# A change to a kernel

A Trainium2 kernel in raw Bass. Each change is traced through the code before it is run; then its result is given, and at the end why.

## The inputs

From the reference program:

~~~python
kernel_name = 'mk_prb_d1_jaxref_r8_6bbae1'
~~~

The reference program's inputs, by name, type and shape:

~~~text
L0_attn_x: float32 [32, 256, 128]
L0_attn_Wq: float32 [128, 128]
L0_attn_Wk: float32 [128, 128]
L0_attn_Wv: float32 [128, 128]
L0_attn_Wo: float32 [128, 128]
L0_ffn_ln1_w: float32 [128]
L0_ffn_ln1_b: float32 [128]
L0_ffn_in_proj_w: float32 [384, 128]
L0_ffn_in_proj_b: float32 [384]
L0_ffn_out_proj_w: float32 [128, 128]
L0_ffn_out_proj_b: float32 [128]
L0_ffn_ln2_w: float32 [128]
L0_ffn_ln2_b: float32 [128]
L0_ffn_router_w: float32 [8, 128]
L0_ffn_w1: float32 [8, 128, 256]
L0_ffn_w2: float32 [8, 256, 128]
~~~

## The kernel

This version passes the check below. Parts that the changes do not touch are left out, as marked.

~~~python
from contextlib import ExitStack
import concourse.bass as bass
from concourse import mybir
F32 = mybir.dt.float32
BF16 = mybir.dt.bfloat16
F16 = mybir.dt.float16
U32 = mybir.dt.uint32
I32 = mybir.dt.int32
ALU = mybir.AluOpType
ACT = mybir.ActivationFunctionType
AX = mybir.AxisListType
P = 128
NB, NS, E = 32, 256, 128
H = 16
D = E // H
EPS = 1e-5
ST = NS // P
FEAT = D + 1
# ... lines 19 to 22 left out
SHIFT = 3 * FEAT
# ... lines 24 to 29 left out
BLOCK = SLOT + FEAT
VCOLS = SLOT + H * BLOCK
LEAD = 4
PE_AT = dict(half1=0, out=5, merge=7, half0=9, project=13, v=3, shift0=5, x=7, qk=9, shift1=13)
DVE_AT = dict(half1=1, out=5, half0=10, statistics=0, shift1=12, shift0=3)
ACT_AT = dict(shift1=0, copy_out=2, v=3, normalise=5, shift0=6, merged=7, x=7, features=9, output=14)
PE_PV = (6, 11, 15, 2)
TILES = 4
QUAD = 4
SEQ = 32
GPOS = TILES * QUAD
GROUPS = NS // GPOS
TOK = TILES * P
NE, FF = 8, 256
FC = FF // P
MASKED = -1.0e30
H2_TOP, W1_TOP = 2.0 ** 4, 2.0 ** 14
TOPK = 2
COLS = TOPK * TILES
BLK = 512
SUBS = BLK // P
BLOCKS = TOPK * NB * NS // BLK + NE
CAP = NB * NS + BLK
XROWS = NE * (CAP + BLK)
ROWW = E + 1
W2_AT = 2 * FF
# ... lines 56 to 61 stand in the diff
    if not isinstance(b, int):
        return (True,) * 5
    return tuple(0 <= b + d < NB for d in range(-1, 4))
def first_steps(step, before={}):
    for b in range(-3, -1):
        if b in before:
            before[b]()
        step(b, b % 2)
def rest_steps(eng, step):
    for b in range(-1, 3):
        step(b, b % 2)
    with eng.Fori(0, NB // 2 - 4) as i:
        step(2 * i + 3, 1)
        step(2 * i + 4, 0)
    for b in range(NB - 5, NB + 1):
        step(b, b % 2)
def row_head(i):
    return i ^ 1
def leading(b, p, h):
    prev, cur, nxt, prep, norm = present(b)
    if h + LEAD < H:
        return nxt, b + 1, 1 - p, h + LEAD
    return prep, b + 2, p, h + LEAD - H
def group_present(g):
    if not isinstance(g, int):
# ... lines 87 to 99 left out
    def next(self):
        self.count += 1
        return self.count
def attention_and_experts_kernel(nc, x, Wq, Wk, Wv, Wo, ln1_w, ln1_b, in_w_t, in_b, out_w_t, out_b,
                                 ln2_w, ln2_b, router_t, w1, w2, out):
    ctx = ExitStack()
    with ctx:
# ... lines 107 to 115 left out
        bank = [ctx.enter_context(nc.psum_tensor(f"bank{i}", [P, 512], F32)) for i in range(8)]
# ... lines 117 to 120 left out
        quad_scores, seq_bank, head_bank, tail_bank = bank[0:4], bank[4:6], bank[6], bank[7]
# ... lines 122 to 151 left out
        feat = sb("feat", [P, 2, ST * H, FEAT])
# ... lines 153 to 156 left out
        slots = [t[:, :, :, :, 0:SHIFT].rearrange("p a s h (m k) -> p a (s h) m k", k=FEAT) for t in stack]
# ... lines 158 to 170 left out
        out_wT = sb("out_wT", [P, E])
        ob_raw = sb("ob_raw", [P, E])
        ob_row = sb("ob_row", [P, E])
        bv_wide = sb("bv_wide", [P, P])
        ones = sb("ones", [P, P])
        ln1w, ln1b, ln2w, ln2b = (sb(n, [P, 1]) for n in ("ln1w", "ln1b", "ln2w", "ln2b"))
        router = sb("router", [P, NE])
        w1_sb = sb("w1_sb", [P, NE, FF])
# ... lines 179 to 201 left out
        Vexp = sb("Vexp", [P, TILES, H, QUAD, FEAT])
# ... lines 203 to 232 left out
        w1_max = sb("w1_max", [P, 1])
        w1_sum = sb("w1_sum", [P, 1])
# ... lines 235 to 254 left out
        hmid = [[sb(f"hmid{k}_{c}", [P, BLK]) for c in range(FC)] for k in range(2)]
# ... lines 256 to 264 left out
        s_setup = sem("s_setup")
# ... lines 266 to 268 left out
        s_dve = sem("s_dve")
        s_centred = sem("s_centred")
        s_norm_ps = sem("s_norm_ps")
        s_norm = sem("s_norm")
# ... lines 273 to 312 left out
        s_masks = sem("s_masks")
        s_bv_ps = sem("s_bv_ps")
# ... lines 315 to 370 left out
        def _(pool):
# ... lines 372 to 378 left out
            pool.memset(ones[:], 1.0).then_inc(s_ident, 1)
# ... lines 380 to 385 left out
            def attention_scales():
                pool.wait_ge(s_norm, 1)
                pool.tensor_tensor(root[:], norm[:], halves[:], ALU.pow)
                pool.tensor_tensor(unroot[:], norm[:], minus_half[:, 0:2], ALU.pow).then_inc(s_root, 1)
                pool.wait_ge(s_gain, 1)
                pool.tensor_tensor(gain_root[:], gain[:], minus_half[:, 0:1], ALU.pow)
                pool.tensor_tensor(var_scale[:], exp_scale[:], halves[:, 0:1], ALU.pow).then_inc(s_gain_root, 1)
# ... lines 393 to 399 left out
            def features_stack(n, p):
# ... lines 401 to 403 left out
                if isinstance(n, int) and n == 0:
# ... lines 405 to 408 left out
                pool.tensor_tensor(sq[:, :, :, 0:4], sq[:, :, :, 0:4], sq[:, :, :, 4:8],
                                   ALU.add).then_inc(s_pool, 1)
                pool.wait_ge(s_pool, own.next())
                pool.tensor_tensor(sq[:, :, :, 0:2], sq[:, :, :, 0:2], sq[:, :, :, 2:4],
                                   ALU.add).then_inc(s_pool, 1)
                pool.wait_ge(s_pool, own.next())
                pool.tensor_tensor(sq[:, :, :, 0], sq[:, :, :, 0], sq[:, :, :, 1], ALU.add).then_inc(s_pool, 1)
# ... lines 416 to 419 left out
                pool.tensor_copy(parts[p][:, :, 0:FEAT], feat[:].rearrange(flat)).then_inc(s_pool, 1)
# ... lines 421 to 439 left out
                if positive(n):
                    pool.wait_ge(s_h2s, n)
                pool.tensor_tensor(rstd2[:], var2[:], minus_half[:, 0:TILES], ALU.pow).then_inc(s_pool, 1)
                pool.wait_ge(s_pool, own.next())
                pool.tensor_tensor(rbias2[:], minus2[:], rstd2[:], ALU.mult).then_inc(s_rstd2, 1)
            def scatter(n, p, k):
                if k == 0:
                    pool.wait_ge(s_dup, n + 1)
                    pool.wait_ge(s_spot, n + 1)
                    pool.tensor_tensor(spare[:], epsilon[0:1, 0:1], epsilon[0:1, 0:1], ALU.add).then_inc(s_pool, 1)
                    pool.wait_ge(s_pool, own.next())
                for t in range(TILES):
                    j = k * TILES + t
                    pool.indirect_dma_start(token_rows, bass.IndirectOffsetOnAxis(spots[p][:, j:j + 1], 0),
                                            rows[p][:, k, t, :].bitcast(U32), None).then_inc(s_scat[p], 16)
            def add_x(n, p):
                pool.wait_ge(s_xattn, n + 1)
                pool.wait_ge(s_xa[p], n * 32 + (64 - 32 * p))
                if positive(n * 32 - 32 * p):
                    pool.wait_ge(s_accd[p], n * 32 - 32 * p)
                pool.tensor_tensor(acc[p][:], x1[:], xa[p][:], ALU.add).then_inc(s_acc, 1)
            def group_step(g, p):
# ... lines 462 to 467 stand in the diff
                    scales2(g)
                    add_x(g, p)
                if late:
                    scatter(g - 1, 1 - p, 1)
                if ahead:
                    scales(g + 3)
# ... lines 474 to 480 stand in the diff
                        pool.wait_ge(s_yd[k], 16 * ((BLOCKS - k + YBUFS - 1) // YBUFS))
                pool.wait_ge(s_placein[p], n * 8 + (16 - 8 * p))
                if positive(n - 1):
                    pool.wait_ge(s_pr_ps, n - 1)
                pool.tensor_tensor(spare[:], epsilon[0:1, 0:1], epsilon[0:1, 0:1], ALU.add).then_inc(s_pool, 1)
                pool.wait_ge(s_pool, own.next())
                for k in range(TOPK):
                    for st in range(ST):
                        pool.indirect_dma_start(ysel[p][:, k, st, :].bitcast(U32), None, expert_out,
                                                bass.IndirectOffsetOnAxis(place[p][:, st, k:k + 1], 0)
                                                ).then_inc(s_sel[p], 16)
            def add_selected(n, p):
                pool.wait_ge(s_sel[p], n * 32 + (64 - 32 * p))
                pool.tensor_tensor(ysel[p][:, 0], ysel[p][:, 0], ysel[p][:, 1], ALU.add).then_inc(s_ysum, 1)
            def store_blocks():
                pool.wait_ge(s_table, 1)
                for i in range(BLOCKS):
                    at = pool.value_load(table[0:1, 0, i:i + 1], min_val=0, max_val=XROWS - BLK)
                    pool.wait_ge(s_y, i + 1)
                    pool.dma_start(expert_out[bass.ds(at, BLK), :].rearrange("(s p) e -> p s e", p=P),
                                   y_sb[i % YBUFS][:].bitcast(U32)).then_inc(s_yd[i % YBUFS], 16)
            def step(b, p):
# ... lines 503 to 513 left out
            def masks():
                pool.memset(onesb[:], 1.0)
                pool.memset(below[:], 1.0)
                pool.memset(head_mask[:], 1.0).then_inc(s_pool, 1)
                pool.wait_ge(s_pool, own.next())
                pool.affine_select(out=below[:], in_=below[:], compare_op=ALU.is_ge, fill=0.0,
                                   base=-1, pattern=[[1, P]], channel_multiplier=-1)
                pool.affine_select(out=head_mask[:], in_=head_mask[:], compare_op=ALU.is_ge, fill=0.0,
                                   base=0, pattern=[[-D, H]], channel_multiplier=1).then_inc(s_pool, 1)
                pool.wait_ge(s_pool, own.next())
                pool.affine_select(out=head_mask[:], in_=head_mask[:], compare_op=ALU.is_ge, fill=0.0,
                                   base=D - 1, pattern=[[D, H]], channel_multiplier=-1).then_inc(s_pool, 1)
                pool.wait_ge(s_pool, own.next())
                pool.memset(seq_eye[0:SEQ], 0.0).then_inc(s_pool, 1)
                pool.wait_ge(s_pool, own.next())
                pool.affine_select(out=seq_eye[0:SEQ], in_=seq_eye[0:SEQ], compare_op=ALU.not_equal, fill=1.0,
                                   base=0, pattern=[[0, QUAD], [-1, SEQ]], channel_multiplier=1).then_inc(s_pool, 1)
                pool.wait_ge(s_pool, own.next())
                pool.memset(causal[0:SEQ], 0.0).then_inc(s_pool, 1)
                pool.wait_ge(s_pool, own.next())
                pool.affine_select(out=causal[0:SEQ], in_=causal[0:SEQ], compare_op=ALU.is_ge, fill=MASKED,
                                   base=0, pattern=[[0, H], [-1, SEQ]], channel_multiplier=1).then_inc(s_pool, 1)
                pool.wait_ge(s_pool, own.next())
                for e in range(NE):
                    pool.memset(index8[:, :, e:e + 1], float(e))
# ... lines 539 to 544 stand in the diff
                    pool.memset(Vexp[q * SEQ:(q + 1) * SEQ, :, :, q, D:D + 1], 1.0).then_inc(s_vones, 1)
                    pool.wait_ge(s_vones, q + 1)
            run_groups(pool, group_step)
            first_steps(step)
            store_blocks()
            rest_steps(pool, step)
        @block.tensor
        def _(pe):
            def mm(o, l, r, start=True, stop=True):
                return pe.matmul(o, l, r, start=start, stop=stop, skip_group_check=True)
            def half16(m):
                return misc[m][:].bitcast(F16)
            def xn_transposes(n, p):
                pe.wait_ge(s_xn, n + 1)
                if isinstance(n, int) and n == 0:
                    pe.wait_ge(s_spot, GROUPS)
                for st in range(ST):
                    ins = pe.transpose(misc[1][:, st * P:(st + 1) * P], xn[:, st, :], ident[:])
                ins.then_inc(s_xt_ps, 1)
            def project_qk(n, p):
                pe.wait_ge(s_xt, n + 1)
                if isinstance(n, int) and n == 0:
                    pe.wait_ge(s_wqk, 1)
                out = misc[1][:].rearrange("p (a s e) -> p s a e", a=2, s=ST)
                for st in range(ST):
                    ins = mm(out[:, st], xnT[p][:, st * P:(st + 1) * P], wqk[:].rearrange("p a h d -> p a (h d)"))
                ins.then_inc(s_qk_ps, 1)
            def project_v(n, p):
                for st in range(ST):
                    ins = mm(misc[1][:, st * P:(st + 1) * P], xnT[p][:, st * P:(st + 1) * P], wv[:])
                ins.then_inc(s_v_ps, 1)
            def stack_transposes(n, p, k):
                m = half16(0).rearrange("p (a g s t) -> p a g s t", a=2, g=HALF, s=ST)
                if k == 0:
                    pe.wait_ge(s_stack, n + 1)
                    if isinstance(n, int) and n == 0:
# ... lines 581 to 599 left out
            def row_pass(n, p, i, st):
                rows, q = head_rows(row_head(i))
                ins = mm(row_scores[i % 3][:, st * NS:(st + 1) * NS],
# ... lines 603 to 610 left out
            def col_pass(b, p, h, tc):
                rows, q = head_rows(h)
                ins = mm(col_scores[h % 2][:, tc * NS:(tc + 1) * NS],
# ... lines 614 to 616 left out
            def pv(b, p, g):
# ... lines 618 to 621 left out
                for tc in range(ST):
                    for j in range(4):
                        h = 4 * g + j
                        c = SLOT + BLOCK * h - SLOT * side
                        ins = mm(pv_bank[32 * j:32 * j + BLOCK, u * NS:(u + 1) * NS],
# ... lines 627 to 642 left out
            def project_out(b, p):
                if isinstance(b, int) and b == 0:
# ... lines 645 to 648 left out
                for st in range(ST):
                    to = misc[0][:, st * P:(st + 1) * P]
                    mm(to, oT_all[:, st * P:(st + 1) * P], wo[:], stop=False)
                    mm(to, ident[:], base_t[p][:, st], start=False, stop=False)
                    ins = mm(to, ident[:], ysel[p][:, 0, st], start=False)
# ... lines 654 to 660 left out
            def hn_transposes(n):
                pe.wait_ge(s_gxh, n + 1)
                if isinstance(n, int) and n == 0:
# ... lines 664 to 670 left out
            def causal_q(n):
                pe.wait_ge(s_hn, n + 1)
                mm(head_bank[:], in_wT[:, 0:E], hnT[:]).then_inc(s_gq_ps, 1)
            def causal_k(n):
                pe.wait_ge(s_gq, n + 1)
                mm(head_bank[:], in_wT[:, E:2 * E], hnT[:]).then_inc(s_gk_ps, 1)
            def causal_v(n):
                for k in range(2):
                    pe.wait_ge(s_kexp[k], n + 1)
                for t in range(TILES):
                    ins = mm(head_bank[:, t * P:(t + 1) * P], hnT[:, t * P:(t + 1) * P], in_wT[:, 2 * E:3 * E])
                ins.then_inc(s_gv_ps, 1)
            def causal_scores(n):
                for k in range(2):
                    pe.wait_ge(s_kexp[k], n + 1)
                for r in range(QUAD):
                    if positive(n):
                        pe.wait_ge(s_sdiff[r], n)
                    part = slice(r * SEQ, (r + 1) * SEQ)
                    mm(quad_scores[r][:], seq_eye[part].rearrange("k q s -> k (q s)"),
                       causal[part].rearrange("k h t -> k (h t)"), stop=False)
                for t in range(TILES):
                    for q in range(QUAD):
                        c = t * P + q * SEQ
                        for r in range(QUAD):
                            part = slice(r * SEQ, (r + 1) * SEQ)
                            ins = mm(quad_scores[r][q * SEQ:(q + 1) * SEQ, t * P:(t + 1) * P],
                                     gqT[part, c:c + SEQ],
                                     Kexp[part, t * QUAD + q].rearrange("p j t -> p (j t)"), start=False)
                            if t == TILES - 1 and q == QUAD - 1:
                                ins.then_inc(s_sc, 1)
            def causal_pv(n):
                for r in range(QUAD):
                    pe.wait_ge(s_spT[r], n + 1)
                pe.wait_ge(s_vexp, n + 1)
# ... lines 706 to 711 stand in the diff
                        ins = mm(seq_bank[h // 8][t * SEQ:(t + 1) * SEQ, c:c + QUAD * FEAT],
                                 sprobT[:, h // QUAD, QUAD * t + h % QUAD, :],
                                 Vexp[:, t, h].rearrange("p n c -> p (n c)"))
                    if h % 8 == 7:
                        ins.then_inc(s_spv, 1)
            def merged_transposes(n):
                for k in range(2):
                    pe.wait_ge(s_son[k], n + 1)
                if positive(n):
                    pe.wait_ge(s_spot, n)
                else:
                    pe.wait_ge(s_setup, 1)
                for q in range(QUAD):
                    ins = pe.transpose(tail_bank[:, q * P:(q + 1) * P], so_nat[:, q].rearrange("p h d -> p (h d)"),
                                       ident[:])
                ins.then_inc(s_a_ps, 1)
            def causal_out(n):
                pe.wait_ge(s_a, n + 1)
                for t in range(TILES):
                    mm(tail_bank[:, t * P:(t + 1) * P], aT[:, t].rearrange("p n s -> p (n s)"), out_wT[:], stop=False)
                    ins = mm(tail_bank[:, t * P:(t + 1) * P], ident[:], ob_row[:], start=False)
                ins.then_inc(s_pj_ps, 1)
            def h2_transposes(n, p):
                pe.wait_ge(s_h2s, n + 1)
                for t in range(TILES):
                    ins = pe.transpose(tail_bank[:, t * P:(t + 1) * P], rows[p][:, 0, t, 0:E], ident[:])
                ins.then_inc(s_h2_ps, 1)
            def router_logits(n):
                pe.wait_ge(s_h2, n + 1)
                for t in range(TILES):
                    ins = mm(tail_bank[:, t * NE:(t + 1) * NE], hn2T[:, t * P:(t + 1) * P], router[:])
                ins.then_inc(s_lg_ps, 1)
            def ranks(n):
                pe.wait_ge(s_pick, n + 1)
                mm(tail_bank[:, 0:(COLS + 1) * NE], below[:], pick[:].rearrange("p j e -> p (j e)"), stop=False)
                for j in range(COLS):
                    ins = mm(tail_bank[:, (j + 1) * NE:(COLS + 1) * NE].rearrange("p (j e) -> p j e", e=NE), onesb[:],
                             pick[:, j:j + 1, :].broadcast_to([P, COLS - j, NE]), start=False, stop=(j == COLS - 1))
                ins.then_inc(s_rank, 1)
            def group_step(g, p):
# ... lines 752 to 757 stand in the diff
                    causal_pv(g)
                if late:
                    ranks(g - 1)
                if head:
                    causal_scores(g + 1)
                if tail:
                    merged_transposes(g)
                if head:
# ... lines 766 to 797 stand in the diff
                if i >= 2:
                    pe.wait_ge(s_turned, i - 1)
                for st in range(SUBS):
                    ins = pe.transpose(turn_bank[i % 2][:, st * P:(st + 1) * P], xrow[i % XBUFS][:, st, 0:E], ident[:])
                ins.then_inc(s_turn_ps, 1)
            def expert_up(i):
                pe.wait_ge(s_turned, i + 1)
                w, x = wrow[i % XBUFS], turned[i % 2]
                for c in range(FC):
                    if i >= 1:
                        pe.wait_ge(s_mid, FC * (i - 1) + c + 1)
                    hi, lo = slice(c * P, (c + 1) * P), slice(FF + c * P, FF + (c + 1) * P)
                    mm(up_bank[c][:], w[:, lo], x[:, 0, :], stop=False)
                    mm(up_bank[c][:], w[:, hi], x[:, 1, :], start=False, stop=False)
                    mm(up_bank[c][:], w[:, hi], x[:, 0, :], start=False).then_inc(s_up, 1)
            def expert_down(i):
                pe.wait_ge(s_mid, FC * (i + 1))
                if i >= 2:
                    pe.wait_ge(s_y, i - 1)
                w2 = wrow[i % XBUFS][:, W2_AT:BIAS_AT].bitcast(F32)
                for st in range(SUBS):
                    for c in range(FC):
                        ins = mm(down_bank[i % 2][:, st * P:(st + 1) * P], hmid[i % 2][c][:, st * P:(st + 1) * P],
                                 w2[:, c * E:(c + 1) * E], start=(c == 0), stop=(c == FC - 1))
# ... lines 822 to 835 left out
            def step(b, p):
                prev, cur, nxt, prep, norm = present(b)
                for h in range(H):
# ... lines 839 to 848 left out
                    if h == PE_AT["half1"] and nxt:
                        if isinstance(b, int) and b < 2:
# ... lines 851 to 896 left out
                        pv(b - 1, 1 - p, 3)
                    for g in range(3):
                        if h == PE_PV[g] and cur:
                            pv(b, p, g)
            run_groups(pe, group_step)
            first_steps(step)
            blocks()
            rest_steps(pe, step)
        @block.vector
        def _(dve):
            own = Own()
            def attention_setup():
                dve.wait_ge(s_dma_w, 64)
                dve.tensor_reduce(wqk_mean[:], wqk_raw[:].rearrange("p a h d -> p (a h) d"), AX.X, ALU.add).then_inc(s_dve, 1)
                dve.wait_ge(s_dve, own.next())
                dve.tensor_scalar(wqk_mean[:], wqk_mean[:], 1.0 / D, None, ALU.mult).then_inc(s_dve, 1)
                dve.wait_ge(s_dve, own.next())
                dve.tensor_tensor(wqk[:].rearrange("p a h d -> p (a h) d"),
                                  wqk_raw[:].rearrange("p a h d -> p (a h) d"),
                                  wqk_mean[:].unsqueeze(2).broadcast_to([P, 2 * H, D]),
                                  ALU.subtract).then_inc(s_dve, 1)
                dve.wait_ge(s_dve, own.next())
                wqk_flat = wqk[:].rearrange("p a h d -> p (a h d)")
# ... lines 920 to 930 stand in the diff
                dve.tensor_scalar(gain[:], span[:], (D / (D - 1.0)) ** 2, 1.0, ALU.mult, ALU.max).then_inc(s_dve, 1)
# ... lines 932 to 937 stand in the diff
                dve.tensor_scalar(exp_scale[:], exp_scale[:], 1.0 / D, None, ALU.mult).then_inc(s_scales, 1)
                dve.wait_ge(s_scales, 1)
                for a in range(2):
                    ins = dve.tensor_scalar(wqk[:, a], wqk[:, a], feat_scale[:, a:a + 1], None, ALU.mult)
                ins.then_inc(s_wqk, 1)
            def x_statistics(n, p):
                dve.wait_ge(s_x[p], n * 8 + (16 - 8 * p))
                if positive(n):
                    dve.wait_ge(s_xn, n)
                for st in range(ST):
                    ins = dve.bn_stats(stats[:, st, :], x_in[p][:, st, :])
                ins.then_inc(s_dve, 1)
                dve.wait_ge(s_dve, own.next())
                for st in range(ST):
                    ins = dve.bn_aggr(mv[:, st, :], stats[:, st, :])
                ins.then_inc(s_dve, 1)
                dve.wait_ge(s_dve, own.next())
                dve.tensor_scalar(var_x[:], mv[:, :, 1], EPS, None, ALU.add)
                dve.tensor_scalar(minus_mean[:], mv[:, :, 0], -1.0, None, ALU.mult).then_inc(s_var, 1)
            def half_out(n, p, k):
                dve.wait_ge(s_half_ps[k], n + 1)
                if positive(H * (n - 2) + 8 * k + 8):
                    dve.wait_ge(s_col, H * (n - 2) + 8 * k + 8)
# ... lines 961 to 991 left out
            def group_statistics(n, p):
# ... lines 993 to 1003 left out
                dve.tensor_scalar(gt[:, 0], gmv[:, :, 1], EPS, None, ALU.add)
                dve.tensor_scalar(gt[:, 1], gmv[:, :, 1], 1.0 + EPS, EPS * EPS, ALU.mult, ALU.add)
# ... lines 1006 to 1021 left out
            def causal_normalise(n, k):
                dve.wait_ge(s_spv, 2 * n + k + 1)
                src = seq_bank[k][:, 0:8 * QUAD * FEAT].rearrange("p (h n c) -> p n h c", h=8, n=QUAD)
# ... lines 1025 to 1031 left out
            def make_x1(n, p):
# ... lines 1033 to 1037 left out
                dve.tensor_tensor(x1[:], tail_bank[:].rearrange("p (t e) -> p t e", t=TILES), gxb[p][:],
                                  ALU.add).then_inc(s_xattn, 1)
            def x1_statistics(n):
# ... lines 1041 to 1051 left out
                dve.tensor_scalar(var2[:], mv2[:, :, 1], 1.0 / H2_TOP ** 2, EPS / H2_TOP ** 2, ALU.mult, ALU.add)
                dve.tensor_scalar(minus2[:], mv2[:, :, 0], -1.0, None, ALU.mult).then_inc(s_var2, 1)
            def choose_values(n):
                dve.wait_ge(s_lg_ps, n + 1)
                dve.tensor_copy(logit[:].rearrange("p t e -> p (t e)"), tail_bank[:, 0:TILES * NE]).then_inc(s_dve, 1)
# ... lines 1057 to 1078 left out
            def make_spots(n, p):
                dve.wait_ge(s_le, n + 1)
                dve.tensor_reduce(lsum[:], lexp[:], AX.X, ALU.add)
                dve.wait_ge(s_rank, n + 1)
                dve.tensor_tensor(spot[:], tail_bank[:, 0:COLS * NE].rearrange("p (j e) -> p j e", e=NE),
                                  base[:].unsqueeze(1).broadcast_to([P, COLS, NE]), ALU.add).then_inc(s_dve, 1)
                dve.wait_ge(s_dve, own.next())
                dve.reciprocal(lsum[:], lsum[:])
                dve.tensor_tensor(base[:], base[:], tail_bank[:, COLS * NE:(COLS + 1) * NE], ALU.add)
                dve.tensor_tensor(spot[:], spot[:], pick[:, 0:COLS, :], ALU.mult).then_inc(s_dve, 1)
                dve.wait_ge(s_dve, own.next())
                dve.tensor_tensor(rows[p][:, :, :, E].rearrange("p k t -> p t k"),
                                  lexp[:, :, 0:TOPK], lsum[:].unsqueeze(2).broadcast_to([P, TILES, TOPK]), ALU.mult)
                dve.tensor_reduce(spotf[:], spot[:], AX.X, ALU.add).then_inc(s_dve, 1)
                dve.wait_ge(s_dve, own.next())
                if positive(n * 32 - 32 * p):
                    dve.wait_ge(s_placed[p], n * 64 - 64 * p)
                dve.tensor_copy(spots[p][:], spotf[:]).then_inc(s_spot, 1)
            def group_step(g, p):
                late, tail, head, norm, ahead = group_present(g)
                own.count = 0
                dve.sem_clear(s_dve)
                if tail:
                    score_maxima(g, 1)
                    block_transposes(g, 0)
                if late:
                    make_x1(g - 1, 1 - p)
                    x1_statistics(g - 1)
                if tail:
# ... lines 1108 to 1115 stand in the diff
                    choose_values(g - 1)
                    choose_experts(g - 1)
                if tail:
                    causal_normalise(g, 0)
                if late:
                    make_spots(g - 1, 1 - p)
                if tail:
                    causal_normalise(g, 1)
                if head:
                    score_maxima(g + 1, 0)
                if isinstance(g, int) and g == -2:
# ... lines 1127 to 1135 stand in the diff
                for r in range(1, QUAD):
                    dve.tensor_copy(causal[r * SEQ:(r + 1) * SEQ], causal[0:SEQ])
                    dve.tensor_copy(seq_eye[r * SEQ:(r + 1) * SEQ], seq_eye[0:SEQ])
                dve.memset(pick[:, COLS, :], 0.0)
                dve.tensor_copy(base[:], expert_at[:])
                dve.tensor_scalar(ln2w_top[:], ln2w[:], 1.0 / H2_TOP, None, ALU.mult)
                dve.tensor_copy(bv_wide[:], in_bT[:, 2:3].broadcast_to([P, P]))
                dve.tensor_scalar(ln2w_abs[:], ln2w[:], -1.0, None, ALU.mult)
                dve.tensor_reduce(quad_mask[:], head_mask[:].rearrange("p (r j) -> p j r", r=QUAD), AX.X,
                                  ALU.add).then_inc(s_dve, 1)
# ... lines 1146 to 1152 stand in the diff
                dve.tensor_reduce(w1_scale[:], w1_sb[:].rearrange("p e f -> p (e f)"), AX.X, ALU.min).then_inc(s_dve, 1)
                dve.wait_ge(s_dve, own.next())
                dve.tensor_scalar(w1_scale[:], w1_scale[:], -1.0, None, ALU.mult).then_inc(s_dve, 1)
                dve.wait_ge(s_dve, own.next())
# ... lines 1157 to 1168 stand in the diff
                dve.tensor_scalar(w1_scale[:], w1_scale[:], ln2w[:, 0:1], W1_TOP, ALU.mult, ALU.mult).then_inc(s_dve, 1)
                dve.wait_ge(s_dve, own.next())
                dve.tensor_scalar(wts[:, :, 0:FF], w1_sb[:], w1_scale[:, 0:1], None, ALU.mult).then_inc(s_dve, 1)
                dve.wait_ge(s_dve, own.next())
                dve.scalar_tensor_tensor(out=wts[:, :, FF:2 * FF], in0=w1_sb[:], scalar=w1_scale[:, 0:1],
                                         in1=wts[:, :, 0:FF], op0=ALU.mult, op1=ALU.subtract).then_inc(s_setup, 1)
            def block_table():
                own.count = 0
                dve.sem_clear(s_dve)
                dve.tensor_copy(ending[:], base[0:1, :]).then_inc(s_ending, 1)
                dve.tensor_tensor(count[:], base[0:1, :], expert_at[0:1, :], ALU.subtract)
                dve.memset(number[:, 0:1], 0.0).then_inc(s_dve, 1)
                dve.wait_ge(s_dve, own.next())
                k = 1
                while k < BLOCKS:
                    m = min(k, BLOCKS - k)
                    dve.tensor_scalar(number[:, k:k + m], number[:, 0:m], float(k), None, ALU.add).then_inc(s_dve, 1)
                    dve.wait_ge(s_dve, own.next())
                    k += m
                dve.tensor_scalar(first_row[:], number[:], float(BLK), None, ALU.mult).then_inc(s_dve, 1)
                dve.wait_ge(s_dve, own.next())
                most = NB * NS // BLK
                dve.tensor_tensor(started[:], first_row[:, 0:most].unsqueeze(1).broadcast_to([1, NE, most]),
                                  count[:].unsqueeze(2).broadcast_to([1, NE, most]), ALU.is_lt).then_inc(s_dve, 1)
                dve.wait_ge(s_dve, own.next())
                dve.tensor_reduce(filled[:], started[:], AX.X, ALU.add).then_inc(s_dve, 1)
                dve.wait_ge(s_dve, own.next())
                dve.tensor_scalar(jump[:], filled[:], -float(BLK), float(CAP), ALU.mult, ALU.add)
                dve.tensor_copy(ends[:, 0:1], filled[:, 0:1]).then_inc(s_dve, 1)
                for e in range(1, NE):
                    dve.wait_ge(s_dve, own.next())
                    dve.tensor_tensor(ends[:, e:e + 1], ends[:, e - 1:e], filled[:, e:e + 1], ALU.add).then_inc(s_dve, 1)
# ... lines 1201 to 1204 left out
                dve.tensor_reduce(owner[:], past[:], AX.X, ALU.add)
# ... lines 1206 to 1208 left out
                dve.tensor_reduce(begin[:], past_jump[:], AX.X, ALU.add).then_inc(s_dve, 1)
                dve.wait_ge(s_dve, own.next())
                dve.tensor_scalar(owner[:], owner[:], float(NE - 1), float(P), ALU.min, ALU.mult)
                dve.tensor_tensor(begin[:], first_row[:], begin[:], ALU.add).then_inc(s_dve, 1)
# ... lines 1213 to 1215 left out
            def turn_out(i):
                dve.wait_ge(s_turn_ps, i + 1)
                if i >= 2:
                    dve.wait_ge(s_up, FC * (i - 1))
# ... lines 1220 to 1287 left out
        def _(act):
# ... lines 1289 to 1323 left out
            def v_out(n, p):
                act.wait_ge(s_v_ps, n + 1)
                if isinstance(n, int) and n == 0:
# ... lines 1327 to 1343 left out
            def hn_out(n):
                act.wait_ge(s_hn_ps, n + 1)
                if isinstance(n, int) and n == 0:
# ... lines 1347 to 1356 left out
            def expand_k(n, k):
                act.wait_ge(s_gk_ps, n + 1)
                if isinstance(n, int) and n == 0:
                    act.wait_ge(s_masks, 1)
# ... lines 1361 to 1366 left out
            def expand_v(n):
                act.wait_ge(s_gv_ps, n + 1)
                if isinstance(n, int) and n == 0:
# ... lines 1370 to 1400 left out
            def merged_rows(n):
# ... lines 1402 to 1404 left out
                act.copy(aT[:], tail_bank[:].rearrange("p (n t s) -> p t n s", n=QUAD, t=TILES)).then_inc(s_a, 1)
# ... lines 1406 to 1416 left out
            def h2_out(n):
# ... lines 1418 to 1420 left out
                act.activation(hn2T[:], tail_bank[:], ACT.Identity, bias=ln2b[:, 0:1],
# ... lines 1422 to 1458 left out
            def hidden(i):
# ... lines 1460 to 1462 left out
                for c in range(FC):
                    act.wait_ge(s_up, FC * i + c + 1)
# ... lines 1465 to 1499 left out
        def _(sp):
# ... lines 1501 to 1530 left out
                if positive(n - 1):
                    sp.wait_ge(s_acc, n - 1)
                for q in range(QUAD):
                    sp.dma_start(xa[p][q * SEQ:(q + 1) * SEQ], token(x, n, q)).then_inc(s_xa[p], 16)
            def store_base(n, p):
                sp.wait_ge(s_acc, n + 1)
                for q in range(QUAD):
                    sp.dma_start(token(out_base, n, q), acc[p][q * SEQ:(q + 1) * SEQ]).then_inc(s_accd[p], 16)
            def store_places(n, p):
                sp.wait_ge(s_spot, n + 1)
                with nc.allow_non_contiguous_dma(reason="a token's places, by position"):
                    for q in range(QUAD):
                        for k in range(TOPK):
                            sp.dma_start(places.rearrange("(g t q) b k -> g q k b t", t=TILES, q=QUAD)[n, q, k],
                                         spots[p][q * SEQ:(q + 1) * SEQ, k * TILES:(k + 1) * TILES]
                                         ).then_inc(s_placed[p], 16)
            def group_step(g, p):
                late, tail, head, norm, ahead = group_present(g)
                if ahead:
                    load_x_group(g + 3, 1 - p)
                if isinstance(g, int) and g == -3:
                    load_group_weights()
                if isinstance(g, int) and g == -2:
# ... lines 1554 to 1561 stand in the diff
                    load_x_again(g + 1, 1 - p)
                if late:
                    store_places(g - 1, 1 - p)
                if tail:
                    store_base(g, p)
            def load_group_weights():
                with nc.allow_non_contiguous_dma(reason="the biases, once"):
                    for dst, src in ((in_wT[:], in_w_t), (in_bT[:], in_b.rearrange("(c p) -> p c", p=P)),
                                     (ln1w[:], ln1_w.rearrange("(p a) -> p a", a=1)),
                                     (ln1b[:], ln1_b.rearrange("(p a) -> p a", a=1)),
                                     (ln2w[:], ln2_w.rearrange("(p a) -> p a", a=1)),
                                     (ln2b[:], ln2_b.rearrange("(p a) -> p a", a=1)),
                                     (router[:], router_t), (out_wT[:], out_w_t)):
                        sp.dma_start(dst, src).then_inc(s_group, 16)
            def load_weights():
                with nc.allow_non_contiguous_dma(reason="weights, once"):
                    sp.dma_start(w1_sb[:], w1.rearrange("e h f -> h e f")).then_inc(s_dma_w1, 16)
                    for dst, src in ((wqk_raw[:, 0], Wq.rearrange("e (h d) -> e h d", h=H)),
                                     (wqk_raw[:, 1], Wk.rearrange("e (h d) -> e h d", h=H)),
                                     (ob_raw[:], out_b.rearrange("(a e) -> a e", a=1).broadcast_to([P, E]))):
                        sp.dma_start(dst, src).then_inc(s_dma_w, 16)
                    sp.dma_start(wv[:], Wv).then_inc(s_dma_w, 16)
                    for c in range(FC):
                        at = W2_AT + 2 * c * E
                        sp.dma_start(wts[:, :, at:at + 2 * E].bitcast(F32),
                                     w2.rearrange("e (c f) h -> c f e h", c=FC)[c]).then_inc(s_dma_w2, 16)
# ... lines 1588 to 1620 left out
            def step(b, p):
# ... lines 1622 to 1628 left out
                if norm and not (isinstance(b, int) and b + 4 >= NB):
# ... lines 1630 to 1663 left out
~~~

## The check

Each version is built for the chip and then run in the instruction-level simulator with its race detector on. The run must end, and the outputs must be finite and agree with the reference within bounds. A version can fail by a data race, a semaphore race, a deadlock, NaN or inf, wrong values, a read of memory that it has not written, or a refusal by the build. The simulator fills memory that was never written with NaN and refuses most reads of bytes that still belong to an earlier tile.

## Change 1, to the kernel above

~~~diff
--- before.py
+++ after.py
@@ -56,6 +56,7 @@
 BIAS_AT = W2_AT + 2 * FC * E
 WROW = BIAS_AT + 2 * FC
 XBUFS, YBUFS = 6, 3
+SPARE_AT = 8 * QUAD * FEAT + QUAD
 def positive(count):
     return not isinstance(count, int) or count > 0
 def present(b):
@@ -462,6 +463,8 @@
                 late, tail, head, norm, ahead = group_present(g)
                 own.count = 0
                 pool.sem_clear(s_pool)
+                if isinstance(g, int) and g == -3:
+                    masks()
                 if isinstance(g, int) and g == -1:
                     attention_scales()
                 if tail:
@@ -474,7 +477,7 @@
                 if tail:
                     scatter(g, p, 0)
                 if isinstance(g, int) and g == -3:
-                    masks()
+                    clear_values()
             def gather(n, p):
                 if isinstance(n, int) and n == 0:
                     for k in range(YBUFS):
@@ -539,6 +542,7 @@
                 for e in range(NE):
                     ins = pool.memset(expert_at[:, e:e + 1], float(e * CAP))
                 ins.then_inc(s_ident, 1)
+            def clear_values():
                 pool.memset(Vexp[:], 0.0).then_inc(s_pool, 1)
                 pool.wait_ge(s_pool, own.next())
                 for q in range(QUAD):
@@ -706,6 +710,8 @@
                 if positive(n):
                     for k in range(2):
                         pe.wait_ge(s_son[k], n)
+                if isinstance(n, int) and n == 1:
+                    pe.wait_ge(s_setup, 2)
                 for h in range(H):
                     c = (h % 8) * QUAD * FEAT
                     for t in range(TILES):
@@ -752,6 +758,8 @@
                 late, tail, head, norm, ahead = group_present(g)
                 if head:
                     causal_k(g + 1)
+                if isinstance(g, int) and g == -1:
+                    weight_sums()
                 if late:
                     router_logits(g - 1)
                 if tail:
@@ -766,32 +774,35 @@
                     causal_v(g + 1)
                 if tail:
                     causal_out(g)
-                    keep_warm(4)
+                    if isinstance(g, int) and g == 0:
+                        expert_biases()
+                    keep_warm(g, 4)
                 if norm:
                     hn_transposes(g + 2)
                 if tail:
-                    keep_warm(4)
+                    keep_warm(g, 4)
                 if norm:
                     causal_q(g + 2)
                 if tail:
-                    keep_warm(4)
+                    keep_warm(g, 4)
                     h2_transposes(g, p)
-                if isinstance(g, int) and g == -1:
-                    expert_setup()
-            def keep_warm(times):
+            def keep_warm(g, times):
+                if isinstance(g, int) and g == 0:
+                    return
                 for i in range(times):
                     mm(seq_bank[0][:], onesb[:], causal[:].rearrange("k h t -> k (h t)"))
-            def expert_setup():
+            def weight_sums():
+                pe.wait_ge(s_masks, 1)
+                mm(tail_bank[:, 2 * E:3 * E], bv_wide[:], out_wT[:])
                 pe.wait_ge(s_centred, 1)
                 mm(tail_bank[:, 0:2 * E], ones[:], wqk_sq[:]).then_inc(s_norm_ps, 1)
-                pe.wait_ge(s_norm, 1)
+            def expert_biases():
                 pe.wait_ge(s_bvw, 1)
-                mm(tail_bank[:, 0:E], bv_wide[:], out_wT[:])
-                mm(tail_bank[:, E:E + 1], ones[:], w1_max[:])
+                mm(seq_bank[0][:, SPARE_AT:SPARE_AT + 1], ones[:], w1_max[:])
                 for e in range(NE):
                     for c in range(FC):
-                        j = E + 1 + e * FC + c
-                        ins = mm(tail_bank[:, j:j + 1], w1_sb[:, e, c * P:(c + 1) * P], ln2b[:, 0:1])
+                        j = SPARE_AT + 1 + e * FC + c
+                        ins = mm(seq_bank[0][:, j:j + 1], w1_sb[:, e, c * P:(c + 1) * P], ln2b[:, 0:1])
                 ins.then_inc(s_bv_ps, 1)
             def turn(i):
                 pe.wait_ge(s_bx[i % XBUFS], 32 * (i // XBUFS + 1))
@@ -920,11 +931,12 @@
                 dve.tensor_tensor(wqk_sq[:], wqk_flat, wqk_flat, ALU.mult).then_inc(s_centred, 1)
             def attention_norms():
                 dve.wait_ge(s_norm_ps, 1)
+                dve.tensor_tensor(ob_row[:], tail_bank[:, 2 * E:3 * E], ob_raw[:], ALU.add)
                 dve.tensor_reduce(norm[:], tail_bank[:, 0:2 * E].rearrange("p (a e) -> p a e", a=2), AX.X,
-                                  ALU.max).then_inc(s_dve, 1)
-                dve.wait_ge(s_dve, own.next())
+                                  ALU.max).then_inc(s_setup, 1)
+                dve.wait_ge(s_setup, 1)
                 dve.tensor_scalar(norm[:], norm[:], float(E), 1.0e-30, ALU.mult, ALU.add).then_inc(s_norm, 1)
-            def attention_scales():
+            def attention_gains():
                 dve.wait_ge(s_root, 1)
                 dve.tensor_tensor(span[:], root[:, 0:1], root[:, 1:2], ALU.mult).then_inc(s_dve, 1)
                 dve.wait_ge(s_dve, own.next())
@@ -932,6 +944,7 @@
                 dve.wait_ge(s_dve, own.next())
                 dve.scalar_tensor_tensor(out=exp_scale[:], in0=span[:], scalar=1.0 / TOP ** 2, in1=gain[:],
                                          op0=ALU.mult, op1=ALU.mult).then_inc(s_gain, 1)
+            def attention_scales():
                 dve.wait_ge(s_gain_root, 1)
                 dve.tensor_scalar(feat_scale[:], unroot[:], gain_root[:, 0:1], TOP, ALU.mult, ALU.mult)
                 dve.tensor_scalar(var_scale[:], var_scale[:], 1.0 / (D - 1), None, ALU.mult)
@@ -1108,8 +1121,15 @@
                     score_maxima(g, 2)
                 if norm:
                     group_statistics(g + 2, p)
+                if isinstance(g, int) and g == -1:
+                    attention_norms()
                 if tail:
                     score_maxima(g, 3)
+                    if isinstance(g, int) and g == 0:
+                        weight_maximum()
+                        attention_scales()
+                    if isinstance(g, int) and g == 1:
+                        bias_columns()
                     for r in range(1, QUAD):
                         block_transposes(g, r)
                 if late:
@@ -1127,9 +1147,9 @@
                     group_setup()
                     attention_setup()
                 if isinstance(g, int) and g == -1:
-                    attention_norms()
+                    attention_gains()
+                if isinstance(g, int) and g == 1:
                     expert_weights()
-                    attention_scales()
             def group_setup():
                 dve.wait_ge(s_group, 16 * 8)
                 dve.wait_ge(s_ident, 3)
@@ -1146,7 +1166,7 @@
                 dve.wait_ge(s_dve, own.next())
                 dve.tensor_scalar(head_bias[:], quad_mask[:], in_bT[:, 1:2], None, ALU.mult)
                 dve.tensor_tensor(ln2w_abs[:], ln2w_abs[:], ln2w[:], ALU.max).then_inc(s_masks, 1)
-            def expert_weights():
+            def weight_maximum():
                 dve.wait_ge(s_masks, 1)
                 dve.wait_ge(s_dma_w1, 16)
                 dve.tensor_reduce(w1_max[:], w1_sb[:].rearrange("p e f -> p (e f)"), AX.X, ALU.max)
@@ -1157,12 +1177,14 @@
                 dve.tensor_tensor(w1_max[:], w1_max[:], w1_scale[:], ALU.max).then_inc(s_dve, 1)
                 dve.wait_ge(s_dve, own.next())
                 dve.tensor_scalar(w1_max[:], w1_max[:], ln2w_abs[:, 0:1], None, ALU.mult).then_inc(s_bvw, 1)
+            def bias_columns():
                 dve.wait_ge(s_bv_ps, 1)
-                dve.tensor_tensor(ob_row[:], tail_bank[:, 0:E], ob_raw[:], ALU.add)
                 dve.tensor_copy(wts[:, :, BIAS_AT:WROW].bitcast(F32),
-                                tail_bank[:, E + 1:E + 1 + NE * FC].rearrange("p (e c) -> p e c", e=NE))
-                dve.tensor_scalar(w1_sum[:], tail_bank[:, E:E + 1], 1.0e-30, None, ALU.add).then_inc(s_setup, 1)
-                dve.wait_ge(s_setup, 1)
+                                seq_bank[0][:, SPARE_AT + 1:SPARE_AT + 1 + NE * FC].rearrange("p (e c) -> p e c", e=NE))
+                dve.tensor_scalar(w1_sum[:], seq_bank[0][:, SPARE_AT:SPARE_AT + 1], 1.0e-30, None,
+                                  ALU.add).then_inc(s_setup, 1)
+            def expert_weights():
+                dve.wait_ge(s_setup, 2)
                 dve.tensor_scalar(up_scale[:], w1_sum[:], 1.0 / (H2_TOP * W1_TOP), None, ALU.mult)
                 dve.reciprocal(w1_scale[:], w1_sum[:]).then_inc(s_dve, 1)
                 dve.wait_ge(s_dve, own.next())
@@ -1554,8 +1576,7 @@
                     load_weights()
                 if isinstance(g, int) and g == 2:
                     clear_ends()
-                if isinstance(g, int) and g == 0:
-                    sp.wait_ge(s_setup, 2)
+                    sp.wait_ge(s_setup, 3)
                     sp.wait_ge(s_dma_w2, 16 * FC)
                     sp.dma_start(weight_rows.rearrange("(e p) c -> p e c", p=P), wts[:].bitcast(U32)).then_inc(s_wput, 16)
                 if head:
~~~

### Trace

**1. Hunks in order.**
- `SPARE_AT = 8 * QUAD * FEAT + QUAD`: D=8, FEAT=9, so 288+4 = 292.
- Pool: `masks()` moves to the start of g=-3. Its tail, the Vexp clearing, becomes `clear_values()` at the old place.
- PE `causal_pv(1)`: new wait `s_setup` ≥ 2.
- PE g=-1: `weight_sums()` after `causal_k(0)`, into tail_bank 0:256 and 256:384. `expert_biases()` runs at g=0 into seq_bank[0] columns 292..308. `keep_warm` is skipped at g=0. `expert_setup` is removed with its waits `s_centred`, `s_norm`, `s_bvw`.
- DVE: `attention_norms` also makes `ob_row` and increments `s_setup` instead of `s_dve`. `attention_scales` splits into gains (g=-1) and scales (g=0). `expert_weights` splits into `weight_maximum` (g=0), `bias_columns` (g=1) and the rest (end of g=1).
- SP: the `weight_rows` store moves from g=0 to g=2 with `s_setup` ≥ 3.

**2. Pool, g=-3.** Does the earlier `masks()` upset the `s_pool` count? `own.count = 0` and `pool.sem_clear(s_pool)` come just before it, and each printed increment in it has its `own.next()` wait, so the count is level on exit. `masks` waits on no other engine. `expert_at` still carries the `s_ident` increment, and DVE's `wait_ge(s_ident, 3)` covers the earlier causal and seq_eye writes as before. `clear_values` adds one `s_pool` increment and its wait, then `s_vones` 1..4, each waited. The body of `scales(0)`, now between them, is left out; it already preceded `masks` in the same step under the same count.

**3. weight_sums at PE g=-1.** Who writes the operands? `bv_wide` is written by `group_setup` before `s_masks`; out_wT is covered by `s_group` ≥ 128, waited there; `ones` by `s_ident` 3. `s_masks` passes all three to PE. `wqk_sq` is covered by `s_centred`. Both come from the end of DVE g=-2, which needs nothing from PE g=-1.
The 256:384 product goes first, then 0:256 with start. By the Trainium skill's PSUM page, a first matmul clears bits over the bank and leaves data, so columns 256:384 survive. Matmuls complete in program order, so `s_norm_ps` on the second covers the first.

**4. tail_bank reuse.** Could PE overwrite tail_bank while DVE reads it? The next printed write is `merged_transposes(0)`, whose non-positive branch does `pe.wait_ge(s_setup, 1)`. The first `s_setup` increment now sits on the reduce in `attention_norms`, after the `ob_row` add on the same queue. Both tail_bank reads are therefore finished. The removed `s_norm` wait guarded the overwriting of tail_bank, and this one replaces it. `causal_out(0)` reads `ob_row` after `s_a`, which follows from `merged_transposes(0)`, so `ob_row` is written. `ob_raw` arrived under `s_dma_w` ≥ 64 at g=-2. The add has one PSUM input, which is legal.

**5. Norm, gain and scale chain.** Is there a cycle?
- DVE g=-1: `group_statistics(1)`, `attention_norms` (`s_norm`=1), `score_maxima(0, 0)`, then gains waits `s_root`.
- Pool finishes g=-2 with `scales(1)`, fed by that `group_statistics(1)`, then takes `s_norm`, posts `s_root` and waits `s_gain`.
- DVE posts `s_gain`; Pool posts `s_gain_root`, then goes on to `scales(2)`.
- DVE at g=0 waits `s_gain_root`, already on its way.

`score_maxima(0, 0)` needs `causal_scores(0)`, which PE issues after `weight_sums`; that waits only for DVE g=-2. There is no cycle. `exp_scale` is rewritten after `s_gain_root`, which Pool posts on the instruction that read it.

**6. weight_maximum at g=0.** It waits `s_masks` and `s_dma_w1`=16 (loaded at SP g=-2). Each `s_dve` increment has a wait, and the last instruction posts `s_bvw`. Block transposes 1..3 come later, and `causal_pv(0)` waits for them on PE. `expert_biases` comes after `causal_out(0)`, so `s_bvw` is already posted by then and PE does not hold DVE. The body of `score_maxima` is left out.

**7. seq_bank[0] at g=0.** Does PE hit bank 4 while DVE reads `causal_pv(0)`? The Trainium skill says a PE write and a DVE read collide per bank and quadrant, whatever the columns. `expert_biases` follows `causal_out(0)`, which waits `s_a`, which follows `merged_transposes(0)` with `s_son[k]` ≥ 1 for both halves. The old `keep_warm` wrote the whole of this bank in the same place under the same waits. Columns reach 293+16 = 309, below 512. Each matmul is a single closed group, so bit clearing loses nothing. `w1_sb` and ln2b are ordered through `s_bvw`.

**8. Keeping columns 292..308 until they are read.** After `expert_biases`, all three `keep_warm` calls of g=0 return early. The next write to bank 4 is `causal_pv(1)`, held by `pe.wait_ge(s_setup, 2)`. The second increment is on the `w1_sum` instruction, after the bias copy. For DVE to reach it at g=1 it needs `make_x1(0)` (`s_pj_ps` from PE g=0), `score_maxima(1, 1..3)` (`causal_scores(1)`, issued at PE g=0) and `s_bv_ps` from PE g=0. None lies behind `causal_pv(1)`. `router_logits(0)` before it needs h2 of group 0, which rests on `make_x1(0)` and `x1_statistics(0)`, ahead of `bias_columns`. The step drains. That g=1 is a Python integer follows from the existing `g == 2` case; `run_groups` itself is left out.

**9. s_setup values.** Increments: 1 norms, 2 `w1_sum`, 3 last wts write, all on DVE in order. `expert_weights` waits 2 before reading `w1_sum`. `w1_scale` is rewritten there after its g=0 use on the same engine, with waits between. Waits in left-out lines cannot be checked.

**10. SP at g=2.** `load_x_group(5)` goes first, then the wait for 3. SP g=1 already waited `s_spot` 1 from `make_spots(0)`, late in DVE g=1, and then `s_acc` 2 in `store_base(1)`, which rests on `make_x1(1)` in DVE g=2, behind `expert_weights`. `load_x_again(2)` was issued at SP g=1, so Pool is not starved. All of wts is written by 3 plus `s_dma_w2` = 32.

**11. Weighing.** The riskiest new access is the DVE read of bank 4 at g=1, and `pe.wait_ge(s_setup, 2)` in `causal_pv(1)` closes it, with `keep_warm` silent at g=0. No printed line opens a race, a cycle or a stale read; what remains is in omitted lines. The forecast is that the version passes.

Verdict before the run: it passes the check (chance of passing: 85 in 100).

### Result

The version passed the check. It also gave the right result on a Trainium2 chip.

## Why change 1 passed

A near version failed with a data race:

~~~text
PsumBankConflict: PSUM bank conflict (core 0): DVE READ(bank4) and the earlier PE WRITE(bank4) both use PSUM bank 4, partitions 0-31, and nothing orders them: the earlier instruction is PE instruction #259 and engine DVE is only synchronized with PE instructions through #251.
Prior Instruction I-1859 :  PE Matmult out=[dt.float32@bank4_set:[[512, 128], [1, 512]]] in=[dt.bfloat16@causal_set:[[512, 128], [1, 512]], dt.bfloat16@onesb_set:[[128, 128], [1, 128]]] start_tensor_calc=True stop_tensor_calc=True tile_size=(128, 128) tile_position=(0, 0) 
[cut]
~~~

From that version to this one:

~~~diff
--- before.py
+++ after.py
@@ -777,16 +777,17 @@
                     if isinstance(g, int) and g == 0:
                         expert_biases()
-                    else:
-                        keep_warm(4)
+                    keep_warm(g, 4)
                 if norm:
                     hn_transposes(g + 2)
                 if tail:
-                    keep_warm(4)
+                    keep_warm(g, 4)
                 if norm:
                     causal_q(g + 2)
                 if tail:
-                    keep_warm(4)
+                    keep_warm(g, 4)
                     h2_transposes(g, p)
-            def keep_warm(times):
+            def keep_warm(g, times):
+                if isinstance(g, int) and g == 0:
+                    return
                 for i in range(times):
                     mm(seq_bank[0][:], onesb[:], causal[:].rearrange("k h t -> k (h t)"))
~~~

It could most easily have broken at the spare columns of `seq_bank[0]`, which is bank 4. At g=0 `expert_biases()` writes columns 292 to 308 there. DVE reads them only at g=1, in `bias_columns()`, after `dve.wait_ge(s_bv_ps, 1)`. That wait covers PE only up to the last bias matmul.

The lines `if isinstance(g, int) and g == 0:` / `return` in `keep_warm` keep PE off the bank for the rest of g=0. At g=1 `pe.wait_ge(s_setup, 2)` in `causal_pv` holds the next write until DVE has finished reading.

The near version skipped just the first `keep_warm(4)` of g=0 and ran the other two. Its message shows this: the earlier PE write to bank 4 takes `causal` and `onesb` as inputs, over 512 columns, which is `keep_warm`. It is PE instruction #259, while DVE is synchronized with PE only through #251. The DVE read is not named; likely it is `bias_columns`, since `causal_normalise` waits on `s_spv`.

The deciding rule is a skill page's: a PE write and a DVE read of one bank and quadrant collide, whatever the columns. The message enforces it. Those matmuls would also have overwritten columns 292 to 308. In the kernel before the change the biases sat in `tail_bank`, which `keep_warm` does not touch.

The trace in hindsight. The forecast was right. Step 8 decided it: all three `keep_warm` calls of g=0 return early, and `causal_pv(1)` waits for the second `s_setup` increment. Step 7 gives the earlier half, the drain of group 0 before the bias matmuls. Step 1 is wrong on one point: of the three waits it calls removed, only `s_norm` is gone from PE; `pe.wait_ge(s_centred, 1)` stays in `weight_sums` and `pe.wait_ge(s_bvw, 1)` in `expert_biases`, as steps 3 and 7 assume. Steps 2, 4, 6, 8 and 9 rested partly on left-out lines: `scales`, the bank of `hn_transposes`, `score_maxima`, `run_groups` and any unseen `s_setup` wait. The simulator pass settles those doubts for that run, and the separate chip result shows right values there.

To carry over. When results are parked in spare columns of a PSUM bank, list every later write to that bank, dummy warm-up matmuls included, up to the read, and check that each is skipped, waits for the reader, or leaves those columns alone and is covered by the reader's wait; disjoint columns alone do not prevent a bank collision.
